# A change to a kernel

A Trainium2 kernel in raw Bass. Each change is traced through the code before it is run; then its result is given, and at the end why.

## The inputs

From the reference program:

~~~python
kernel_name = 'mk_adaln_d1_jaxref_r8_b2a806'
~~~

The reference program's inputs, by name, type and shape:

~~~text
L0_attn_hidden_states: float32 [2, 512, 512]
L0_attn_Wq: float32 [512, 4096]
L0_attn_bq: float32 [4096]
L0_attn_Wk: float32 [512, 1024]
L0_attn_bk: float32 [1024]
L0_attn_Wv: float32 [512, 1024]
L0_attn_bv: float32 [1024]
L0_attn_Wo: float32 [4096, 512]
L0_attn_bo: float32 [512]
L0_ffn_gate_w: float32 [8, 512]
L0_ffn_base_w: float32 [512, 512]
L0_ffn_base_b: float32 [512]
L0_ffn_lora_A: float32 [8, 16, 512]
L0_ffn_lora_B: float32 [8, 512, 16]
L0_c: float32 [2, 512]
L0_wmod: float32 [512, 3072]
~~~

## The kernel

This version passes the check below. Parts that the changes do not touch are left out, as marked.

~~~python
from contextlib import ExitStack
import concourse.bass as bass
from concourse import mybir
B, S, HID = 2, 512, 512
H, G, D = 32, 8, 128
R = H // G
P = 128
KT = HID // P
NT = S // P
E, RANK = 8, 16
EPS = 1e-5
SCALE = float(D) ** -0.5
MASKED = -(2.0 ** 127)
SLOTS = B * NT
TRI = [0, 1, 3, 6, 10]
ITEMS = 2 + R
ROPES = 1 + R
K_, V_ = 0, 2
QS = [1, 3, 4, 5]
LORA_PAD = 256
NM = B * NT
V2 = [2, 3, 4, 5]
SPLIT_AT = {(0, 0): [0, 1], (0, 3): [2], (1, 0): [3, 4, 5]}
FILLS = [(1, 0, 3), (1, 0, 3), (2, 1, 2, 3), (2, 1, 1, 1, 3)]
WO_ORDER = [0, 3, 1, 2]
WO_POOL = 1
F32 = mybir.dt.float32
F32R = mybir.dt.float32r
U32 = mybir.dt.uint32
ALU = mybir.AluOpType
ACT = mybir.ActivationFunctionType
def adaln_block(nc, x, Wq, Wk, Wv, Wo, bq, bk, bv, bo, gateT, baseT, base_b, loraAT, loraB, c, wmod,
                consts, iota8, out):
    ctx = ExitStack()
    with ctx:
        def sb(name, shape, dt=F32, stack=ctx):
            return stack.enter_context(nc.sbuf_tensor(name, shape, dt))
        def sem(name):
            return ctx.enter_context(nc.semaphore(name))
# ... lines 40 to 46 left out
        siluT = sb("siluT", [P, KT, B])
# ... lines 48 to 66 left out
        PS = [ctx.enter_context(nc.psum_tensor(f"bank{k}", [P, 512], F32)) for k in range(8)]
        s_bank = [PS[0], PS[1], PS[2], PS[0]]
        pt_bank = [PS[3], PS[4]]
        ctx_bank = PS[5]
        A_, B_ = PS[6], PS[7]
# ... lines 72 to 74 left out
        s_wm = [sem(f"s_wm{k}") for k in range(2)]
        s_rawk, s_rawv, s_rawq, s_rawo = sem("s_rawk"), sem("s_rawv"), sem("s_rawq"), sem("s_rawo")
        s_expc, s_silu = sem("s_expc"), sem("s_silu")
        s_modp, s_mod = sem("s_modp"), sem("s_mod")
        s_half, s_var, s_rstd = sem("s_half"), sem("s_var"), sem("s_rstd")
        s_dve = sem("s_dve")
        s_xn, s_xnT, s_ht, s_hhi, s_hlo = sem("s_xn"), sem("s_xnT"), sem("s_ht"), sem("s_hhi"), sem("s_hlo")
# ... lines 82 to 87 left out
        s_ctx, s_ctxhi, s_ctxlo, s_o, s_acc = sem("s_ctx"), sem("s_ctxhi"), sem("s_ctxlo"), sem("s_o"), sem("s_acc")
        t_x = [sem(f"t_x{m}") for m in range(NM)]
        t_wm = [sem(f"t_wm{v}") for v in V2]
# ... lines 91 to 100 left out
        with ExitStack() as attn:
# ... lines 102 to 108 left out
            rawo = sb("rawo", [P, R, HID], F32, attn)
# ... lines 110 to 114 left out
            prob = [sb("prob0", [P, R, 3 * P], F32, attn), sb("prob1", [P, R, 4 * P], F32, attn)]
            pthi = sb("pthi", [P, NT, R * P], F32R, attn)
            ptlo = sb("ptlo", [P, NT, R * P], F32R, attn)
            ctxhi = sb("ctxhi", [P, R * P], F32R, attn)
            ctxlo = sb("ctxlo", [P, R * P], F32R, attn)
            ropeA = sb("ropeA", [P, 2, S], F32, attn)
            ropeB = sb("ropeB", [P, 2, S], F32, attn)
            ht = prob[0][:, :, :].rearrange("p a n -> p (a n)").rearrange("p (a n) -> p a n", n=S)
            HT = 3
            def flat(buf):
                return buf.rearrange("p a n -> p (a n)")
            baser = rawq
            base = {"hi": hThi[:, :, 0:HID], "lo": hTlo[:, :, 0:HID]}
            lar = rawo[:, 0, :].rearrange("p (t n) -> p t n", t=KT)
            la = {"hi": hThi[:, :, S:S + LORA_PAD], "lo": hTlo[:, :, S:S + LORA_PAD]}
            lbr = rawo[:, 1, :]
            lb = {hl: flat(wqkv[hl][:, V_, :, :]) for hl in ("hi", "lo")}
            xs = [rawo[:, 2, :], rawo[:, 3, :], rawq[:, 2, :], rawq[:, 3, :],
                  rawo[:, 0, :], rawo[:, 1, :], rawo[:, 2, :], rawo[:, 3, :]]
# ... lines 134 to 139 left out
            RING = len(ring)
            def h2(m):
                return ring[m % RING].rearrange("p (f n) -> p f n", f=KT)
            def h2s(hl, m):
                return wqkv[hl][:, (K_, QS[0], QS[2], QS[3])[m % RING], :, :]
            def lw(m):
                return rawq[:, 1, (m % 2) * P:(m % 2 + 1) * P]
            def lws(hl, m):
                return wqkv[hl][:, QS[1], m % 2, :]
# ... lines 149 to 153 left out
            def raw_item(k):
                if k == K_:
                    return rawk[:, :, :]
                if k == V_:
                    return rawv[:, :, :]
                return rawq[:, :, QS.index(k) * P:(QS.index(k) + 1) * P]
            def wait_raw(eng, g, k):
                eng.wait_ge(s_rawk if k == K_ else s_rawv if k == V_ else s_rawq, 16 * g + 16)
            def slot(g, b, i):
                return g * SLOTS + (NT * b + i)
            def unit(g, b):
                return g * B + b
            def pts(g, b, i):
                return g * (2 * TRI[NT]) + (b * TRI[NT] + TRI[i])
            def following(g, b, i):
                i += 1
                if i == NT:
                    i, b = 0, b + 1
                if b == B:
                    b, g = 0, g + 1
                return g, b, i
            def ahead(g, b, i, last):
                if last and b == 1:
                    return [], B_
                if i == NT - 1:
                    return ([] if last else [(g + 1, b, K_, A_), (g + 1, b, QS[0], B_)]), A_
                gn, bn = (g, 1) if b == 0 else (g + 1, 0)
                return {0: ([(gn, bn, V_, B_)], A_),
                        1: ([(gn, bn, QS[1], B_)], A_),
                        2: ([(gn, bn, QS[2], B_), (gn, bn, QS[3], A_)], B_)}[i]
            def late(g, b, i, last):
                if i == 0 and not (last and b == 1):
                    return ((g, 1) if b == 0 else (g + 1, 0)) + (QS[0],)
                if i == 3 and not (last and b == 1):
                    return ((g, 1) if b == 0 else (g + 1, 0)) + (QS[3],)
                return None
            def last_group(g):
                return isinstance(g, int) and g == G - 1
            def bc_before(b, i):
                return min(max(NT * b + i - 1, 0), 2 * B)
            def rope_no(k):
                return 0 if k == K_ else 1 + QS.index(k)
            def parity(b, r):
                return (b * ROPES + r) % 2
            main = attn.enter_context(nc.Block())
            @main.sync
            def _(sp):
                xv = x.rearrange("b (t p) n -> b p t n", p=P)
                sp.dma_start(cT[:, :, :], c.rearrange("b (p t) -> p b t", t=KT)).then_inc(s_c, 16)
                wms = wmod.rearrange("(p t) n -> p t n", t=KT)
                sp.dma_start(rawo[:, :, :], wms[:, :, 0:HID]).then_inc(s_wm[0], 16)
                for h, half_ in enumerate((ropeA, ropeB)):
                    sp.dma_start(half_[:, :, :], wms[:, 2 * h:2 * h + 2, HID:2 * HID]).then_inc(s_wm[1], 16)
                sp.dma_start(acc[:, 0:NT, :], xv[0]).then_inc(s_x[0], 16)
                sp.dma_start(const[:, 3 * S:], consts[:, 3 * S:]).then_inc(s_ident, 16)
                sp.dma_start(bq_sb[:, :], bq).then_inc(s_bias, 16)
                sp.dma_start(bk_sb[:, :], bk).then_inc(s_bias, 16)
                sp.dma_start(bv_sb[:, :], bv).then_inc(s_bias, 16)
                sp.dma_start(rawk[:, :, :], Wk[0]).then_inc(s_rawk, 16)
                sp.dma_start(rawq[:, :, :], Wq[0]).then_inc(s_rawq, 16)
                sp.dma_start(rawv[:, :, :], Wv[0]).then_inc(s_rawv, 16)
                sp.dma_start(acc[:, NT:2 * NT, :], xv[1]).then_inc(s_x[1], 16)
                sp.dma_start(const[:, 0:3 * S], consts[:, 0:3 * S]).then_inc(s_const, 16)
                for k, v in enumerate(V2):
                    sp.wait_ge(s_modp, k + 1)
                    sp.dma_start(rawo[:, :, :], wms[:, :, v * HID:(v + 1) * HID]).then_inc(t_wm[k], 16)
                sp.wait_ge(s_modp, len(V2) + 1)
                sp.dma_start(rawo[:, :, :], Wo[0]).then_inc(s_rawo, 16)
                sp.wait_ge(s_xnT, B * KT)
                for t in range(B * NT):
                    sp.dma_start(acc[:, t, :], bo.broadcast_to([P, HID])).then_inc(s_bo, 16)
                def loads(g):
                    sp.wait_ge(s_wlo, g * ITEMS + ITEMS)
                    sp.dma_start(rawk[:, :, :], Wk[bass.ds(g + 1, 1)]).then_inc(s_rawk, 16)
                    sp.dma_start(rawv[:, :, :], Wv[bass.ds(g + 1, 1)]).then_inc(s_rawv, 16)
                    sp.dma_start(rawq[:, :, :], Wq[bass.ds(g + 1, 1)]).then_inc(s_rawq, 16)
                    sp.wait_ge(s_wolo, g * (R - 1) + (R - 1))
                    sp.wait_ge(s_wolo_pool, g + 1)
                    sp.dma_start(rawo[:, :, :], Wo[bass.ds(g + 1, 1)]).then_inc(s_rawo, 16)
                with sp.Fori(0, G - 1) as g:
                    loads(g)
# ... lines 235 to 237 left out
                def x_load(m):
                    sp.dma_start(xs[m], xt[m]).then_inc(t_x[m], 16)
# ... lines 240 to 250 left out
                x_load(2)
                sp.dma_start(bb, base_b.broadcast_to([P, HID])).then_inc(t_bb, 16)
                x_load(3)
                sp.wait_ge(t_lalo, 1)
# ... lines 255 to 268 left out
            def _(pe):
                def three(out, whi, wlo, xhi, xlo, start, stop):
                    nc.tensor.matmul(out, whi, xhi, start=start, stop=False)
                    nc.tensor.matmul(out, whi, xlo, start=False, stop=False)
                    return nc.tensor.matmul(out, wlo, xhi, start=False, stop=stop)
                def project(g, b, k, bank, tiles=range(KT)):
                    if tiles[0] == 0:
                        pe.wait_ge(s_wlo, g * ITEMS + (k + 1))
                    for t in tiles:
                        last = three(bank[:, :], wqkv["hi"][:, k, t, :], wqkv["lo"][:, k, t, :],
                                     hThi[:, t, b * S:(b + 1) * S], hTlo[:, t, b * S:(b + 1) * S],
                                     t == 0, t == KT - 1)
                    if tiles[-1] == KT - 1:
                        last.then_inc(s_proj, 1)
                def turn_v(g, b):
                    pe.wait_ge(s_vt, unit(g, b) + 1)
                    for t in range(NT):
                        last = nc.tensor.transpose(pt_bank[1][:, t * P:(t + 1) * P], vt[:, t * P:(t + 1) * P], ident)
                    last.then_inc(s_vtr, 1)
                def scores(g, b, i, h, first=False):
                    n = slot(g, b, i)
                    if i == 0:
                        pe.wait_ge(s_qklo, unit(g, b) * ROPES + (h + 2))
                    if last_group(g) and h == 1 and bc_before(b, i - 1):
                        pe.wait_ge(t_bcd, bc_before(b, i - 1))
                    if not first or h == 3:
                        pe.wait_ge(s_exp, {0: n * R, 1: n * R - 2, 2: n * R - 1, 3: n * R + 1}[h])
                    w = max(2, i + 1) * P
                    q = slice(i * P, (i + 1) * P)
                    three(s_bank[h][:, 0:w], qkhi[:, b, 1 + h, q], qklo[:, b, 1 + h, q],
                          qkhi[:, b, 0, 0:w], qklo[:, b, 0, 0:w], True, True).then_inc(s_scores, 1)
                def turn(g, b, i, j):
                    if j == 0:
                        pe.wait_ge(s_prob, slot(g, b, i) * R + R)
                    if j == 1 and i == 1 and vt_ahead:
                        pe.wait_ge(s_vlo, unit(g, b) + 2)
                    if j >= 2:
                        pe.wait_ge(s_ptlo, pts(g, b, i) + (j - 1))
                    for h in range(R):
                        last = nc.tensor.transpose(pt_bank[j % 2][:, h * P:(h + 1) * P],
                                                   prob[i % 2][:, h, j * P:(j + 1) * P], ident)
                    last.then_inc(s_pt, 1)
                def values(g, b, i, tiles):
                    if last_group(g) and b == 1 and tiles[0] == 0:
                        pe.wait_ge(t_h, KT * (i + 1))
                    for j in tiles:
                        pe.wait_ge(s_ptlo, pts(g, b, i) + (j + 1))
                        last = three(ctx_bank[:, :], vhi[:, b, j, :], vlo[:, b, j, :],
                                     pthi[:, j, :], ptlo[:, j, :], j == 0, j == i)
                    if tiles[-1] == i:
                        last.then_inc(s_ctx, 1)
                def output(g, b, i, bank):
                    pe.wait_ge(s_ctxlo, slot(g, b, i) + 1)
                    for h in range(R):
                        if (b, i) == (0, 0):
                            if h == WO_ORDER[WO_POOL]:
                                pe.wait_ge(s_wolo_pool, g + 1)
                            else:
                                k = WO_ORDER.index(h)
                                pe.wait_ge(s_wolo, g * (R - 1) + (k + 1 if k < WO_POOL else k))
                        last = three(bank[:, :], ctxhi[:, h * P:(h + 1) * P], ctxlo[:, h * P:(h + 1) * P],
                                     wo["hi"][:, h, :], wo["lo"][:, h, :], h == 0, h == R - 1)
                    last.then_inc(s_o, 1)
                def bank_free(g, b, i, what):
                    n, ropes = slot(g, b, i), (unit(g, b) + 1) * ROPES
                    if what == "out":
                        if i <= 1 or (b == 1 and not items):
                            pe.wait_ge(s_acc, n + 1)
                        elif i == 2:
                            pe.wait_ge(s_rope, ropes + 4)
                        else:
                            pe.wait_ge(s_rope, ropes + (ROPES + 1 if items else ROPES))
                    elif what == V_:
                        pe.wait_ge(s_rope, ropes + 2)
                    elif what == QS[1]:
                        pe.wait_ge(s_vt, unit(g, b) + 2)
                    elif what == QS[2]:
                        pe.wait_ge(s_rope, ropes + 3)
                    elif what == K_:
                        pe.wait_ge(s_rope, ropes + 5)
                    else:
                        pe.wait_ge(s_acc, n + 1)
                def vector(v, src):
                    nonlocal last
                    for f in range(KT):
                        for t in range(KT):
                            last = nc.tensor.matmul(modp[:, (v * KT + f) * B:(v * KT + f + 1) * B],
                                                    src(t)[:, f * P:(f + 1) * P], siluT[:, t, :],
                                                    start=t == 0, stop=t == KT - 1)
                last = None
                pe.wait_ge(s_silu, 1)
                for v, src in ((0, lambda t: rawo[:, t, :]), (1, lambda t: (ropeA, ropeB)[t // 2][:, t % 2, :])):
                    pe.wait_ge(s_wm[v], 16 if v == 0 else 32)
                    vector(v, src)
                last.then_inc(s_modp, 1)
                def next_vector(v):
                    pe.wait_ge(t_wm[v - 2], 16)
                    vector(v, lambda t: rawo[:, t, :])
                    last.then_inc(s_modp, 1)
                pe.wait_ge(s_ident, 16)
                def turn_x(b):
                    for f in range(KT):
                        m = b * KT + f
                        if f == 0:
                            pe.wait_ge(s_xn, (b + 1) * NT)
                        if m >= 4:
                            pe.wait_ge(s_ht, m - 3)
                        for t in range(NT):
                            src = (prob[1] if b == 0 else acc)[:, b * NT + t, f * P:(f + 1) * P]
                            last = nc.tensor.transpose(PS[m % 4][:, t * P:(t + 1) * P], src, ident)
                        last.then_inc(s_xnT, 1)
                turn_x(0)
                pe.wait_ge(s_mod, 1)
                next_vector(2)
                pe.wait_ge(s_hlo, KT)
                project(0, 0, K_, A_)
                project(0, 0, QS[0], B_)
                turn_x(1)
                next_vector(3)
                pe.wait_ge(s_rope, 1)
                project(0, 0, V_, A_)
                pe.wait_ge(s_rope, 2)
                project(0, 0, QS[1], B_)
                next_vector(4)
                pe.wait_ge(s_vt, 1)
                project(0, 0, QS[2], A_)
                pe.wait_ge(s_rope, 3)
                project(0, 0, QS[3], B_)
                turn_v(0, 0)
                next_vector(5)
                pe.wait_ge(s_hlo, 2 * KT)
                pe.wait_ge(s_rope, 4)
                project(0, 1, K_, A_)
                pe.wait_ge(s_rope, 5)
                project(0, 1, QS[0], B_)
                for h in range(R):
                    scores(0, 0, 0, h, first=True)
                pe.wait_ge(t_mod, 1)
                def broadcast(b, i):
                    pe.wait_ge(s_exp, (slot(G - 1, b, i) + 1) * R + 2)
                    pe.wait_ge(t_ncol, bc_before(b, i) + 1)
                    for f in range(KT):
                        last = nc.tensor.matmul(bc_bank[:, f * P:(f + 1) * P], ncol[:, f, :], ident,
                                                start=True, stop=True)
                    last.then_inc(t_bc, 1)
                def turn_rows(m):
                    pe.wait_ge(t_xn, m + 1)
                    for f in range(KT):
                        last = nc.tensor.transpose(xT_bank[m][:, f * P:(f + 1) * P],
                                                   xs[m][:, f * P:(f + 1) * P], ident)
                    last.then_inc(t_xT, 1)
                def low_rank(m):
                    if m == 0:
                        pe.wait_ge(t_gw, 32)
                        pe.wait_ge(s_acc, slot(G - 1, 1, 0) + 1)
                    elif m < NT:
                        pe.wait_ge(t_prod, m)
# ... lines 426 to 440 left out
                def turn_low(m):
                    pe.wait_ge(t_lw, m + 1)
                    nc.tensor.transpose(low_bank[m][:, 3 * P:4 * P], lw(m), ident).then_inc(t_lwT, 1)
                def linear(m):
                    if m == 0:
                        pe.wait_ge(t_baselo, KT)
                    if m < NT:
                        pe.wait_ge(t_lwlo, m + 1)
                    elif m > NT:
                        pe.wait_ge(t_prod, m - 1)
                    else:
                        pe.wait_ge(s_acc, G * SLOTS + 1)
                    for t in range(KT):
                        three(y_bank[m][:, :], h2s("hi", m)[:, t, :], h2s("lo", m)[:, t, :],
                              base["hi"][:, t, :], base["lo"][:, t, :], t == 0, False)
                def experts(m):
                    if m == 0:
                        pe.wait_ge(t_lblo, 1)
                    pe.wait_ge(t_lwlo, m + 1)
                    three(y_bank[m][:, :], lws("hi", m), lws("lo", m), lb["hi"], lb["lo"], False, True)\
                        .then_inc(t_y, 1)
                def slots(g, b, i, last):
# ... lines 463 to 469 left out
                    def fill(n):
                        for item, t in parts[:n]:
                            if t == 0:
                                bank_free(g, b, i, item[2])
                            project(*item, range(t, t + 1))
                        del parts[:n]
                    def fill_rows(step, m):
                        if second and m >= 0:
                            step(m)
                    def score(h):
                        if more:
                            scores(*nxt, h)
# ... lines 482 to 499 left out
                    values(g, b, i, range(0, min(i + 1, 2)))
                    fill_rows(experts, i - 1)
                    if i >= 2:
                        fill(FILLS[i][-2])
                        values(g, b, i, range(2, i + 1))
                    fill(FILLS[i][-1])
                    fill_rows(low_rank, i)
                    bank_free(g, b, i, "out")
                    if last and (b == 1 or i == NT - 1):
                        pe.wait_ge(s_ctxlo, slot(g, b, i) + 1)
                        turn_rows(0 if b == 0 else i + 1)
                    output(g, b, i, obank)
                    if items and items[0][2] == V_:
                        turn_v(items[0][0], items[0][1])
                    if last and bc_before(*following(g, b, i)[1:]) > bc_before(b, i) and more:
                        broadcast(b, i)
                items, vt_ahead = [], True
                with pe.Fori(0, G - 1) as g:
                    for b in range(B):
# ... lines 519 to 540 left out
            def _(act):
                def whi(g, k):
                    wait_raw(act, g, k)
                    nc.scalar.activation(wqkv["hi"][:, k, :, :], raw_item(k), ACT.Copy).then_inc(s_whi, 1)
                def qk_high(g, b, k):
                    r = rope_no(k)
                    act.wait_ge(s_rot, unit(g, b) * ROPES + (r + 1))
                    nc.scalar.activation(qkhi[:, b, r, :], ropeA[:, parity(b, r), :], ACT.Copy).then_inc(s_qkhi, 1)
                def v_copy(g, b):
                    act.wait_ge(s_proj, unit(g, b) * ITEMS + (V_ + 1))
                    nc.scalar.activation(vt[:, :], A_[:, :] if prologue else B_[:, :], ACT.Identity,
                                         bias=bv_sb[:, bass.ds(g, 1)]).then_inc(s_vt, 1)
                def v_high(g, b):
                    act.wait_ge(s_vtr, unit(g, b) + 1)
                    nc.scalar.activation(vhi[:, b, :, :], pt_bank[1][:, :].rearrange("p (t d) -> p t d", t=NT),
                                         ACT.Copy).then_inc(s_vhi, 1)
                def exponent(g, b, i, h):
                    act.wait_ge(s_negmax, slot(g, b, i) * R + (h + 1))
                    nc.scalar.activation(prob[i % 2][:, h, 0:(i + 1) * P], s_bank[h][:, 0:(i + 1) * P], ACT.Exp,
                                         bias=negmax[:, i % 2, h:h + 1], scale=-1.0,
                                         accum_out=rowsum[:, i % 2, h:h + 1]).then_inc(s_exp, 1)
                def pt_high(g, b, i, j):
                    act.wait_ge(s_pt, pts(g, b, i) + (j + 1))
                    nc.scalar.activation(pthi[:, j, :], pt_bank[j % 2][:, :], ACT.Copy).then_inc(s_pthi, 1)
                def base_high(t):
                    act.wait_ge(t_base, 16)
                    nc.scalar.activation(base["hi"][:, t, :], baser[:, t, :], ACT.Copy).then_inc(t_basehi, 1)
                def modulate_rows(m):
# ... lines 569 to 584 left out
                    if m >= RING:
                        act.wait_ge(t_y, m - RING + 1)
                    nc.scalar.activation(h2s("hi", m), h2(m), ACT.Copy).then_inc(t_hhi, 1)
                def gate_exp(m):
                    act.wait_ge(t_diff, m + 1)
                    nc.scalar.activation(small[:, 1:2], small[:, 0:1], ACT.Exp).then_inc(t_e, 1)
                def low_high(m):
                    act.wait_ge(t_lwT, m + 1)
                    nc.scalar.activation(lws("hi", m), low_bank[m][:, 3 * P:4 * P], ACT.Copy).then_inc(t_lwhi, 1)
                act.wait_ge(s_c, 16)
                nc.scalar.activation(siluT[:, :, :], cT[:, :, :].rearrange("p b t -> p t b"), ACT.Exp, scale=-1.0)\
# ... lines 596 to 600 left out
                def modulate(b):
                    act.wait_ge(s_mod, 1)
                    for m in range(b * KT, (b + 1) * KT):
                        if m >= HT:
                            act.wait_ge(s_hlo, m - HT + 1)
                        act.wait_ge(s_xnT, m + 1)
                        nc.scalar.activation(ht[:, m % HT, :], PS[m % 4][:, :], ACT.Identity,
                                             bias=modT[:, 0, m % KT, b:b + 1], scale=modT[:, 1, m % KT, b:b + 1])\
                            .then_inc(s_ht, 1)
# ... lines 610 to 621 left out
                def slots(g, b, i, last):
                    items, _ = ahead(g, b, i, last)
                    nxt = following(g, b, i)
                    more = not (last and (b, i) == (B - 1, NT - 1))
                    left = late(g, b, i, last)
                    second = last and b == 1
                    def exp(h):
                        if more:
                            exponent(*nxt, h)
                    def ctx_high():
                        act.wait_ge(s_ctx, slot(g, b, i) + 1)
                        nc.scalar.activation(ctxhi[:, :], ctx_bank[:, :], ACT.Copy).then_inc(s_ctxhi, 1)
                    def wo_high(h):
                        if (b, i) == (0, 0):
                            if h == WO_ORDER[0]:
                                act.wait_ge(s_rawo, 16 * g + 16)
                                act.wait_ge(s_acc, g * SLOTS + 1)
                            nc.scalar.activation(wo["hi"][:, h, :], rawo[:, h, :], ACT.Copy).then_inc(s_wohi, 1)
                    if left:
                        qk_high(*left)
                    exp(0)
# ... lines 643 to 660 left out
                    def next_weights():
                        for k in ([] if last else SPLIT_AT.get((b, i), [])):
                            act.wait_ge(s_proj, g * (2 * ITEMS) + (ITEMS + k + 1))
                            whi(g + 1, k)
# ... lines 665 to 674 left out
                    if last and (b, i) == (0, 3):
                        act.wait_ge(s_proj, G * B * ITEMS)
                        act.wait_ge(t_la, 16)
                        nc.scalar.activation(la["hi"][:, :, 0:P], lar, ACT.Copy).then_inc(t_lahi, 1)
                        act.wait_ge(t_lb, 16)
                        nc.scalar.activation(lb["hi"], lbr, ACT.Copy).then_inc(t_lbhi, 1)
                        modulate_rows(0)
                    if second:
# ... lines 683 to 706 left out
                def wlow(g, k):
                    pool.wait_ge(s_whi, g * ITEMS + (k + 1))
                    nc.gpsimd.tensor_tensor(wqkv["lo"][:, k, :, :], raw_item(k),
                                            wqkv["hi"][:, k, :, :].bitcast(F32), ALU.subtract).then_inc(s_wlo, 1)
                def rotate(g, b, k):
                    r = rope_no(k)
                    q = parity(b, r)
                    pool.wait_ge(s_rope, unit(g, b) * ROPES + (r + 1))
                    nc.gpsimd.tensor_tensor(ropeA[:, q, :], ropeA[:, q, :], ropeB[:, q, :], ALU.add).then_inc(s_rot, 1)
                def qk_low(g, b, k):
                    r = rope_no(k)
                    pool.wait_ge(s_qkhi, unit(g, b) * ROPES + (r + 1))
                    nc.gpsimd.tensor_tensor(qklo[:, b, r, :], ropeA[:, parity(b, r), :],
                                            qkhi[:, b, r, :].bitcast(F32), ALU.subtract).then_inc(s_qklo, 1)
                def normalise(g, b, i, h):
                    if h % 2 == 0:
                        pool.wait_ge(s_rinv, slot(g, b, i) * 2 + (h // 2 + 1))
                    p = prob[i % 2][:, h, 0:(i + 1) * P]
                    nc.gpsimd.tensor_tensor(p, p, rinv[:, i % 2, h:h + 1].to_broadcast([P, (i + 1) * P]),
                                            ALU.mult).then_inc(s_prob, 1)
                def deviation(b):
                    pool.wait_ge(s_var, b + 1)
                    cols = slice(b * NT, (b + 1) * NT)
                    nc.gpsimd.tensor_tensor(rstd[:, cols], var[:, cols], half[:, cols], ALU.pow).then_inc(s_rstd, 1)
                chain = [0]
                def link(ins):
                    chain[0] += 1
                    ins.then_inc(t_pool, 1)
                    pool.wait_ge(t_pool, chain[0])
                def gated(m):
                    a = acc[:, m, :]
                    pool.wait_ge(s_acc, slot(G - 1, m // NT, m % NT) + 2)
                    pool.wait_ge(t_bcd, m // NT + 1)
                    link(nc.gpsimd.tensor_tensor(a, a, ga_rows[m // NT], ALU.mult))
                    pool.wait_ge(t_x[m], 16)
                    nc.gpsimd.tensor_tensor(a, a, xs[m], ALU.add).then_inc(t_gated, 1)
                def deviation_rows(m):
                    pool.wait_ge(t_var, m + 1)
                    nc.gpsimd.tensor_tensor(rstd[:, m:m + 1], var[:, m:m + 1], half[:, m:m + 1], ALU.pow)\
                        .then_inc(t_rstd, 1)
                def add_bias(m):
                    pool.wait_ge(t_gbb, m // NT + 1)
                    pool.wait_ge(t_xn, m + 1)
                    link(nc.gpsimd.tensor_tensor(acc[:, m, :], acc[:, m, :], gbb[m // NT], ALU.add))
                def finish(m):
                    pool.wait_ge(t_prod, m + 1)
                    nc.gpsimd.tensor_tensor(acc[:, m, :], acc[:, m, :], ring[m % RING], ALU.add).then_inc(t_out, 1)
# ... lines 754 to 824 left out
            def _(dve):
                chain = [0]
                def link(ins):
                    chain[0] += 1
                    ins.then_inc(s_dve, 1)
                    dve.wait_ge(s_dve, chain[0])
# ... lines 831 to 849 left out
                def v_low(g, b):
                    dve.wait_ge(s_vhi, unit(g, b) + 1)
                    nc.vector.tensor_tensor(vlo[:, b, :, :], pt_bank[1][:, :].rearrange("p (t d) -> p t d", t=NT),
                                            vhi[:, b, :, :].bitcast(F32), ALU.subtract).then_inc(s_vlo, 1)
                def maximum(g, b, i, h):
                    w = (i + 1) * P
                    dve.wait_ge(s_scores, slot(g, b, i) * R + (h + 1))
                    dve.nop(nofuse=True)
                    nc.vector.tensor_tensor_reduce(out=s_bank[h][:, 0:w], in0=s_bank[h][:, 0:w], in1=mask[:, S - w:S],
                                                   scale=-SCALE, scalar=3.0e38, op0=ALU.add, op1=ALU.min,
                                                   accum_out=negmax[:, i % 2, h:h + 1]).then_inc(s_negmax, 1)
                def invert(g, b, i, pair):
                    dve.wait_ge(s_exp, slot(g, b, i) * R + (2 * pair + 2))
                    nc.vector.reciprocal(rinv[:, i % 2, 2 * pair:2 * pair + 2],
                                         rowsum[:, i % 2, 2 * pair:2 * pair + 2]).then_inc(s_rinv, 1)
                def pt_low(g, b, i, j):
                    dve.wait_ge(s_pthi, pts(g, b, i) + (j + 1))
                    nc.vector.tensor_tensor(ptlo[:, j, :], pt_bank[j % 2][:, :], pthi[:, j, :].bitcast(F32),
                                            ALU.subtract).then_inc(s_ptlo, 1)
                def copy_vectors():
                    dve.wait_ge(s_modp, len(V2) + 1)
                    link(nc.vector.tensor_copy(modT[:, 2:6, :, :].rearrange("p v f b -> p (v f b)"),
                                               modp[:, 2 * KT * B:6 * KT * B]))
                    nc.vector.tensor_scalar(modT[:, 4, :, :], modT[:, 4, :, :], 1.0, None, ALU.add).then_inc(t_mod, 1)
                    for v in (2, 5):
                        m = modT[:, v, :, :].rearrange("p f b -> p (f b)")
                        s, n = neg[:, 0, :], neg[:, 1, :]
                        link(nc.vector.tensor_scalar(s, m, 0.0, 2.0, ALU.is_ge, ALU.mult))
                        link(nc.vector.tensor_scalar(s, s, -1.0, None, ALU.add))
                        link(nc.vector.tensor_tensor(n, s, m, ALU.mult))
                        link(nc.vector.tensor_scalar(n, n, 0.25, None, ALU.max))
                        link(nc.vector.tensor_tensor(m, s, n, ALU.mult))
                def repeat(k):
                    nc.vector.tensor_copy(ncol, modT[:, (2, 5)[k // B], :, k % B:k % B + 1].to_broadcast([P, KT, P]))\
                        .then_inc(t_ncol, 1)
                def copy_row(k):
                    dve.wait_ge(t_bc, k + 1)
                    nc.vector.tensor_copy((ga_rows + gb_rows)[k], bc_bank[:, :]).then_inc(t_bcd, 1)
                def bias_row(b):
                    dve.wait_ge(t_bb, 16)
                    nc.vector.tensor_tensor(gbb[b], bb, gb_rows[b], ALU.mult).then_inc(t_gbb, 1)
                def base_low(t):
                    dve.wait_ge(t_basehi, t + 1)
                    nc.vector.tensor_tensor(base["lo"][:, t, :], baser[:, t, :], base["hi"][:, t, :].bitcast(F32),
                                            ALU.subtract).then_inc(t_baselo, 1)
                def row_stats(m):
                    dve.wait_ge(t_gated, m + 1)
                    link(nc.vector.bn_stats(stats[:, m, :], acc[:, m, :]))
                    link(nc.vector.bn_aggr(mv[:, m, :], stats[:, m, :]))
                    nc.vector.tensor_scalar(var[:, m:m + 1], mv[:, m, 1:2], EPS, None, ALU.add).then_inc(t_var, 1)
                def norm_rows(m):
                    dve.wait_ge(t_rstd, m + 1)
                    nc.vector.tensor_scalar(xs[m], acc[:, m, :], mv[:, m, 0:1], rstd[:, m:m + 1],
                                            ALU.subtract, ALU.mult).then_inc(t_xn, 1)
                def rows_low(m):
                    dve.wait_ge(t_hhi, m + 1)
                    nc.vector.tensor_tensor(h2s("lo", m), h2(m), h2s("hi", m).bitcast(F32),
                                            ALU.subtract).then_inc(t_hlo, 1)
                def route(m):
                    dve.wait_ge(t_low, m + 1)
                    if m == 0:
                        dve.wait_ge(t_gw, 32)
                    logits = low_bank[m][:, LORA_PAD:LORA_PAD + E]
                    link(nc.vector.max(top[:, :], logits))
                    link(nc.vector.max_index(topi[:, :], top[:, :], logits))
                    link(nc.vector.tensor_copy(small[:, 4:6], topi[:, 0:2]))
                    nc.vector.tensor_tensor(small[:, 0:1], top[:, 1:2], top[:, 0:1], ALU.subtract).then_inc(t_diff, 1)
                def weigh(m):
                    dve.wait_ge(t_e, m + 1)
# ... lines 919 to 932 left out
                def low_low(m):
                    dve.wait_ge(t_lwhi, m + 1)
                    nc.vector.tensor_tensor(lws("lo", m), low_bank[m][:, 3 * P:4 * P], lws("hi", m).bitcast(F32),
                                            ALU.subtract).then_inc(t_lwlo, 1)
                def gate_product(m):
                    dve.wait_ge(t_y, m + 1)
                    nc.vector.tensor_tensor(ring[m % RING], y_bank[m][:, :], gb_rows[m // NT], ALU.mult)\
                        .then_inc(t_prod, 1)
# ... lines 941 to 945 left out
                def statistics(b):
                    dve.wait_ge(s_x[b], 16)
                    for t in range(b * NT, (b + 1) * NT):
                        last = nc.vector.bn_stats(stats[:, t, :], acc[:, t, :])
                    link(last)
                def layer_norm(b):
                    tiles = range(b * NT, (b + 1) * NT)
                    for t in tiles:
                        last = nc.vector.bn_aggr(mv[:, t, :], stats[:, t, :])
                    link(last)
                    nc.vector.tensor_scalar(var[:, b * NT:(b + 1) * NT], mv[:, b * NT:(b + 1) * NT, 1],
                                            EPS, None, ALU.add).then_inc(s_var, 1)
                    dve.wait_ge(s_rstd, b + 1)
                    for t in tiles:
                        dst = (prob[1] if b == 0 else acc)[:, t, :]
                        nc.vector.tensor_scalar(dst, acc[:, t, :], mv[:, t, 0:1], rstd[:, t:t + 1],
                                                ALU.subtract, ALU.mult).then_inc(s_xn, 1)
                def split_input(b):
                    for m in range(b * KT, (b + 1) * KT):
                        dve.wait_ge(s_ht, m + 1)
                        cols = slice(b * S, (b + 1) * S)
                        nc.vector.tensor_copy(hThi[:, m % KT, cols], ht[:, m % HT, :]).then_inc(s_hhi, 1)
                        dve.wait_ge(s_hhi, m + 1)
                        nc.vector.tensor_tensor(hTlo[:, m % KT, cols], ht[:, m % HT, :],
                                                hThi[:, m % KT, cols].bitcast(F32), ALU.subtract).then_inc(s_hlo, 1)
                statistics(0)
                layer_norm(0)
                dve.wait_ge(s_modp, 1)
                nc.vector.tensor_copy(modT[:, 0, :, :].rearrange("p f b -> p (f b)"), modp[:, 0:KT * B])
                nc.vector.tensor_scalar(modT[:, 1, :, :].rearrange("p f b -> p (f b)"), modp[:, KT * B:2 * KT * B],
                                        1.0, None, ALU.add).then_inc(s_mod, 1)
                for k in range(ITEMS):
                    dve.wait_ge(s_whi, k + 1)
                    nc.vector.tensor_tensor(wqkv["lo"][:, k, :, :], raw_item(k), wqkv["hi"][:, k, :, :].bitcast(F32),
                                            ALU.subtract).then_inc(s_wlo, 1)
                split_input(0)
                statistics(1)
# ... lines 983 to 1001 left out
                def slots(g, b, i, last):
                    items, obank = ahead(g, b, i, last)
                    nxt = following(g, b, i)
                    more = not (last and (b, i) == (B - 1, NT - 1))
                    def top(h):
                        if more:
                            maximum(*nxt, h)
                            if h == 3:
                                invert(*nxt, 1)
                    def ctx_low():
                        dve.wait_ge(s_ctxhi, slot(g, b, i) + 1)
                        nc.vector.tensor_tensor(ctxlo[:, :], ctx_bank[:, :], ctxhi[:, :].bitcast(F32),
                                                ALU.subtract).then_inc(s_ctxlo, 1)
                    def wo_low(k):
                        h = WO_ORDER[k]
                        if (b, i) == (0, 0):
                            dve.wait_ge(s_wohi, g * R + (k + 1))
                            nc.vector.tensor_tensor(wo["lo"][:, h, :], rawo[:, h, :], wo["hi"][:, h, :].bitcast(F32),
                                                    ALU.subtract).then_inc(s_wolo, 1)
                    top(0)
                    top(1)
                    pt_low(g, b, i, 0)
# ... lines 1024 to 1063 left out
                    if last and b == 1:
                        rows_low(i + 1)
                    dve.wait_ge(s_o, slot(g, b, i) + 1)
                    a = acc[:, b * NT + i, :]
                    nc.vector.tensor_tensor(a, obank[:, :], a, ALU.add).then_inc(s_acc, 1)
# ... lines 1069 to 1114 left out
def kernel(**inputs):
# ... lines 1116 to 1128 left out
    def by_group(w, n):
        return w.reshape(KT, P, G, n).transpose(2, 1, 0, 3)
# ... lines 1131 to 1142 left out
    for name, v in arrays.items():
        v = np.ascontiguousarray(v)
        data[f"in_{name}"] = v
        args.append(nc.dram_tensor(f"in_{name}", v.shape, mybir.dt.from_np(v.dtype), kind="ExternalInput").ap())
    out = nc.dram_tensor("out", (B, S, HID), F32, kind="ExternalOutput").ap()
# ... lines 1148 to 1151 left out
~~~

## The check

Each version is built for the chip and then run in the instruction-level simulator with its race detector on. The run must end, and the outputs must be finite and agree with the reference within bounds. A version can fail by a data race, a semaphore race, a deadlock, NaN or inf, wrong values, a read of memory that it has not written, or a refusal by the build. The simulator fills memory that was never written with NaN and refuses most reads of bytes that still belong to an earlier tile.

## Change 1, to the kernel above

~~~diff
--- before.py
+++ after.py
@@ -21,9 +21,10 @@
 NM = B * NT
 V2 = [2, 3, 4, 5]
 SPLIT_AT = {(0, 0): [0, 1], (0, 3): [2], (1, 0): [3, 4, 5]}
-FILLS = [(1, 0, 3), (1, 0, 3), (2, 1, 2, 3), (2, 1, 1, 1, 3)]
+FILLS = [(1, 1, 2), (1, 1, 2), (2, 1, 2, 3), (2, 1, 1, 1, 3)]
 WO_ORDER = [0, 3, 1, 2]
 WO_POOL = 1
+CTX_HALVES = [slice(0, 2 * P), slice(2 * P, 4 * P)]
 F32 = mybir.dt.float32
 F32R = mybir.dt.float32r
 U32 = mybir.dt.uint32
@@ -121,6 +122,9 @@
             ropeB = sb("ropeB", [P, 2, S], F32, attn)
             ht = prob[0][:, :, :].rearrange("p a n -> p (a n)").rearrange("p (a n) -> p a n", n=S)
             HT = 3
+            halves = [ropeA[:, :, :], ropeB[:, :, :]]
+            wmt = {0: [rawo[:, :, :]], 1: halves, 2: [rawo[:, :, :]], 3: halves, 4: [rawo[:, :, :]],
+                   5: [prob[1][:, :, :]]}
             def flat(buf):
                 return buf.rearrange("p a n -> p (a n)")
             baser = rawq
@@ -202,8 +206,8 @@
                 sp.dma_start(cT[:, :, :], c.rearrange("b (p t) -> p b t", t=KT)).then_inc(s_c, 16)
                 wms = wmod.rearrange("(p t) n -> p t n", t=KT)
                 sp.dma_start(rawo[:, :, :], wms[:, :, 0:HID]).then_inc(s_wm[0], 16)
-                for h, half_ in enumerate((ropeA, ropeB)):
-                    sp.dma_start(half_[:, :, :], wms[:, 2 * h:2 * h + 2, HID:2 * HID]).then_inc(s_wm[1], 16)
+                for h, part in enumerate(wmt[1]):
+                    sp.dma_start(part, wms[:, 2 * h:2 * h + 2, HID:2 * HID]).then_inc(s_wm[1], 16)
                 sp.dma_start(acc[:, 0:NT, :], xv[0]).then_inc(s_x[0], 16)
                 sp.dma_start(const[:, 3 * S:], consts[:, 3 * S:]).then_inc(s_ident, 16)
                 sp.dma_start(bq_sb[:, :], bq).then_inc(s_bias, 16)
@@ -212,12 +216,23 @@
                 sp.dma_start(rawk[:, :, :], Wk[0]).then_inc(s_rawk, 16)
                 sp.dma_start(rawq[:, :, :], Wq[0]).then_inc(s_rawq, 16)
                 sp.dma_start(rawv[:, :, :], Wv[0]).then_inc(s_rawv, 16)
+                def wm_load(v, dst):
+                    t = 0
+                    for part in dst:
+                        n = part.shape[1]
+                        sp.dma_start(part, wms[:, t:t + n, v * HID:(v + 1) * HID]).then_inc(t_wm[v - 2], 16)
+                        t += n
+                sp.wait_ge(s_modp, 1)
+                wm_load(2, wmt[2])
                 sp.dma_start(acc[:, NT:2 * NT, :], xv[1]).then_inc(s_x[1], 16)
+                sp.wait_ge(s_modp, 2)
+                wm_load(3, wmt[3])
                 sp.dma_start(const[:, 0:3 * S], consts[:, 0:3 * S]).then_inc(s_const, 16)
-                for k, v in enumerate(V2):
-                    sp.wait_ge(s_modp, k + 1)
-                    sp.dma_start(rawo[:, :, :], wms[:, :, v * HID:(v + 1) * HID]).then_inc(t_wm[k], 16)
-                sp.wait_ge(s_modp, len(V2) + 1)
+                sp.wait_ge(s_xnT, KT)
+                wm_load(5, wmt[5])
+                sp.wait_ge(s_modp, 3)
+                wm_load(4, wmt[4])
+                sp.wait_ge(s_modp, 5)
                 sp.dma_start(rawo[:, :, :], Wo[0]).then_inc(s_rawo, 16)
                 sp.wait_ge(s_xnT, B * KT)
                 for t in range(B * NT):
@@ -318,8 +333,9 @@
                     if tiles[-1] == i:
                         last.then_inc(s_ctx, 1)
                 def output(g, b, i, bank):
-                    pe.wait_ge(s_ctxlo, slot(g, b, i) + 1)
                     for h in range(R):
+                        if h % 2 == 0:
+                            pe.wait_ge(s_ctxlo, slot(g, b, i) * 2 + (h // 2 + 1))
                         if (b, i) == (0, 0):
                             if h == WO_ORDER[WO_POOL]:
                                 pe.wait_ge(s_wolo_pool, g + 1)
@@ -348,23 +364,18 @@
                         pe.wait_ge(s_rope, ropes + 5)
                     else:
                         pe.wait_ge(s_acc, n + 1)
-                def vector(v, src):
-                    nonlocal last
+                def vector(v):
+                    pe.wait_ge(s_wm[v] if v < 2 else t_wm[v - 2], 16 * len(wmt[v]))
+                    each = KT // len(wmt[v])
                     for f in range(KT):
                         for t in range(KT):
                             last = nc.tensor.matmul(modp[:, (v * KT + f) * B:(v * KT + f + 1) * B],
-                                                    src(t)[:, f * P:(f + 1) * P], siluT[:, t, :],
-                                                    start=t == 0, stop=t == KT - 1)
-                last = None
+                                                    wmt[v][t // each][:, t % each, f * P:(f + 1) * P],
+                                                    siluT[:, t, :], start=t == 0, stop=t == KT - 1)
+                    last.then_inc(s_modp, 1)
                 pe.wait_ge(s_silu, 1)
-                for v, src in ((0, lambda t: rawo[:, t, :]), (1, lambda t: (ropeA, ropeB)[t // 2][:, t % 2, :])):
-                    pe.wait_ge(s_wm[v], 16 if v == 0 else 32)
-                    vector(v, src)
-                last.then_inc(s_modp, 1)
-                def next_vector(v):
-                    pe.wait_ge(t_wm[v - 2], 16)
-                    vector(v, lambda t: rawo[:, t, :])
-                    last.then_inc(s_modp, 1)
+                vector(0)
+                vector(1)
                 pe.wait_ge(s_ident, 16)
                 def turn_x(b):
                     for f in range(KT):
@@ -379,30 +390,31 @@
                         last.then_inc(s_xnT, 1)
                 turn_x(0)
                 pe.wait_ge(s_mod, 1)
-                next_vector(2)
+                vector(2)
+                vector(3)
                 pe.wait_ge(s_hlo, KT)
                 project(0, 0, K_, A_)
                 project(0, 0, QS[0], B_)
                 turn_x(1)
-                next_vector(3)
                 pe.wait_ge(s_rope, 1)
                 project(0, 0, V_, A_)
                 pe.wait_ge(s_rope, 2)
                 project(0, 0, QS[1], B_)
-                next_vector(4)
                 pe.wait_ge(s_vt, 1)
                 project(0, 0, QS[2], A_)
                 pe.wait_ge(s_rope, 3)
                 project(0, 0, QS[3], B_)
                 turn_v(0, 0)
-                next_vector(5)
                 pe.wait_ge(s_hlo, 2 * KT)
                 pe.wait_ge(s_rope, 4)
                 project(0, 1, K_, A_)
                 pe.wait_ge(s_rope, 5)
                 project(0, 1, QS[0], B_)
-                for h in range(R):
+                for h in range(R - 1):
                     scores(0, 0, 0, h, first=True)
+                vector(4)
+                scores(0, 0, 0, R - 1, first=True)
+                vector(5)
                 pe.wait_ge(t_mod, 1)
                 def broadcast(b, i):
                     pe.wait_ge(s_exp, (slot(G - 1, b, i) + 1) * R + 2)
@@ -506,7 +518,7 @@
                     fill_rows(low_rank, i)
                     bank_free(g, b, i, "out")
                     if last and (b == 1 or i == NT - 1):
-                        pe.wait_ge(s_ctxlo, slot(g, b, i) + 1)
+                        pe.wait_ge(s_ctxlo, slot(g, b, i) * 2 + 2)
                         turn_rows(0 if b == 0 else i + 1)
                     output(g, b, i, obank)
                     if items and items[0][2] == V_:
@@ -630,7 +642,8 @@
                             exponent(*nxt, h)
                     def ctx_high():
                         act.wait_ge(s_ctx, slot(g, b, i) + 1)
-                        nc.scalar.activation(ctxhi[:, :], ctx_bank[:, :], ACT.Copy).then_inc(s_ctxhi, 1)
+                        for c in CTX_HALVES:
+                            nc.scalar.activation(ctxhi[:, c], ctx_bank[:, c], ACT.Copy).then_inc(s_ctxhi, 1)
                     def wo_high(h):
                         if (b, i) == (0, 0):
                             if h == WO_ORDER[0]:
@@ -867,7 +880,7 @@
                     nc.vector.tensor_tensor(ptlo[:, j, :], pt_bank[j % 2][:, :], pthi[:, j, :].bitcast(F32),
                                             ALU.subtract).then_inc(s_ptlo, 1)
                 def copy_vectors():
-                    dve.wait_ge(s_modp, len(V2) + 1)
+                    dve.wait_ge(s_modp, 2 + len(V2))
                     link(nc.vector.tensor_copy(modT[:, 2:6, :, :].rearrange("p v f b -> p (v f b)"),
                                                modp[:, 2 * KT * B:6 * KT * B]))
                     nc.vector.tensor_scalar(modT[:, 4, :, :], modT[:, 4, :, :], 1.0, None, ALU.add).then_inc(t_mod, 1)
@@ -970,7 +983,7 @@
                                                 hThi[:, m % KT, cols].bitcast(F32), ALU.subtract).then_inc(s_hlo, 1)
                 statistics(0)
                 layer_norm(0)
-                dve.wait_ge(s_modp, 1)
+                dve.wait_ge(s_modp, 2)
                 nc.vector.tensor_copy(modT[:, 0, :, :].rearrange("p f b -> p (f b)"), modp[:, 0:KT * B])
                 nc.vector.tensor_scalar(modT[:, 1, :, :].rearrange("p f b -> p (f b)"), modp[:, KT * B:2 * KT * B],
                                         1.0, None, ALU.add).then_inc(s_mod, 1)
@@ -1009,9 +1022,10 @@
                             if h == 3:
                                 invert(*nxt, 1)
                     def ctx_low():
-                        dve.wait_ge(s_ctxhi, slot(g, b, i) + 1)
-                        nc.vector.tensor_tensor(ctxlo[:, :], ctx_bank[:, :], ctxhi[:, :].bitcast(F32),
-                                                ALU.subtract).then_inc(s_ctxlo, 1)
+                        for k, c in enumerate(CTX_HALVES):
+                            dve.wait_ge(s_ctxhi, slot(g, b, i) * 2 + (k + 1))
+                            nc.vector.tensor_tensor(ctxlo[:, c], ctx_bank[:, c], ctxhi[:, c].bitcast(F32),
+                                                    ALU.subtract).then_inc(s_ctxlo, 1)
                     def wo_low(k):
                         h = WO_ORDER[k]
                         if (b, i) == (0, 0):
~~~

### Trace

1. Hunks in the diff's order.
- Constants: `FILLS[0]` and `FILLS[1]` go from (1, 0, 3) to (1, 1, 2); `CTX_HALVES` is two 256-column slices.
- `halves` and `wmt` name the staging buffers for six modulation matrices: `rawo`, `ropeA`/`ropeB`, `prob[1]`.
- SP: the v=1 load loops over `wmt[1]`. `wm_load` issues v=2, 3, 5, 4 under waits on `s_modp` and `s_xnT`.
- PE: `output` waits on `s_ctxlo` per pair of heads. `vector` does its own wait and increments `s_modp` each time. v=3 moves before the first projection; v=4 and v=5 move around the last opening score.
- PE before `turn_rows`: wait value 2n+2.
- ACT and DVE: ctx high and low parts go in halves over `ctx_bank` = PS[5].
- DVE: `s_modp` waits become 6 and 2.

2. Do the fills still cover every tile? V_ at i=0 and QS[1] at i=1 each have four tiles, and 1+1+2 = 1+0+3 = 4. Entries for i=2 and i=3 sum to 8. `fill` waits for the bank only at t == 0, and the first count is still 1. Tile order stays 0, 1, 2, 3. The calls using the early entries are left out; the old sum of 4 needs entries 0 and -1 only, so whether entry 1 is consumed cannot be closed from the printed lines. The i=2 tuple (2, 1, 2, 3) needs entry 1 to reach 8, which makes a common call for it likely.

3. Do the `s_modp` counts agree? `vector(0)` gives 1, `vector(1)` 2, v=2 3, v=3 4, v=4 5, v=5 6. The early DVE copy waits for 2, and `copy_vectors` waits for 2+4 = 6. SP reuses `rawo` for v=2 at 1, after v=0 was read; the ropes for v=3 at 2; `rawo` for v=4 at 3; `rawo` for Wo at 5, after v=4. All match.

4. Do the DMA waits match? `wmt[3]` has two parts, each adding 16 to `t_wm[1]`; `vector(3)` waits for 32 with `each` = 2, so t=0,1 read `ropeA` and t=2,3 `ropeB`. v=0, 2, 4 and 5 have one part, 16, `each` = 4. Each semaphore is waited on at its full total, so the Trainium skill's warning about two DMAs sharing one semaphore does not bite. `prob[1]` is [128, 4, 512], exactly wms[:, 0:4, 512 columns].

5. Is `prob[1]` free for v=5? `layer_norm(0)` writes it and `turn_x(0)` reads it. `sp.wait_ge(s_xnT, KT)` needs four increments, each on the last transpose of a block, so the reads are over. `turn_x(1)` and `layer_norm(1)` use `acc`. `ht` lies in `prob[0]`. The next printed writer is `exponent(0,0,1,h)`, whose `s_negmax` needs scores issued after `vector(5)`; PE matmuls complete in program order. Closed.

6. Are the ropes free for v=3? The load waits for `vector(1)`. The rope computation itself is left out, but it consumes projected banks, and the first projection now follows `vector(3)` on PE. `last.then_inc(s_proj, 1)` in that projection therefore implies the v=3 reads are done. `rotate` follows `s_rope`. Closed as far as printed.

7. Does anything overwrite modp now that v=4 and v=5 come later? Its declaration is left out. The passing order overwrote PS[0..3] in `turn_x(1)`, PS[4] in `turn_v`, and A_/B_ in projections between vectors whose results were copied together at the end, so only PS[5] can hold it. The opening scores use PS[0], PS[1], PS[2], PS[0]. `values` writes PS[5] only after `pe.wait_ge(t_mod, 1)`, and the linked copy finishes before `t_mod` rises. Each group runs start to stop without interleaving, so `first_mm` clearing other bits harms nothing.

8. Can the start hang? SP reaches v=2 after `vector(0)`; v=3 after `vector(1)`; x[1] and const are issued by then. v=5 needs `turn_x(0)`, which needs `s_ident`, issued earlier, and `s_xn`. v=4 needs `vector(2)`. None waits on a later load. `scores(0,0,0,3)` waits for `s_exp` >= 1, hence for the DVE's first maximum. If `copy_vectors` came before that maximum, the DVE would wait for 6 while PE stands at 5: a hang. The DVE prologue is left out, so the placement is not shown. PE's wait for `t_mod` after all opening scores fits a call after the maxima but does not prove it. This stays open.

9. Wo now loads after `vector(4)`. The printed user, `wo_high`, is in `slots` at (0, 0) and waits `16 * g + 16`. SP then loads `bo` into `acc` after `s_xnT` 8. No printed prologue wait needs either.

10. Ctx counts: slot n, ACT raises `s_ctxhi` to 2n+1 and 2n+2; the DVE waits for the same and raises `s_ctxlo`. For n=0, head 0 waits 1 and head 2 waits 2; for n=5, 11 and 12; for the last slot, n=63, 127 and 128. Heads 0 and 1 use columns 0:256, heads 2 and 3 256:512. All halves match.

11. Are buffers reused safely? Next `values` writes PS[5] after `output` has waited for 2n+2, so both DVE reads are complete, and the ACT reads before them. Next `ctx_high` needs a new `s_ctx`, behind `output` on PE, so `ctxhi` is free; `ctxlo` follows the same chain. Closed.

12. Do the halves collide on PS[5]? After the first ACT half, `s_ctxhi` = 2n+1 lets the DVE read columns 0:256 while ACT's second activation reads 256:512 of the same bank and all quadrants. Nothing orders these two reads. The Trainium skill's page "PSUM — Partial Sum Buffer" says reads by ScalarE and VectorE of one bank × quadrant at once raise PSUM_COLLISION, even at disjoint columns. On silicon this is a real hazard. No bytes are written by either access, though, so an ordinary race between a write and another access does not exist here. Whether the simulator flags two reads is not shown.

13. The passing version ran the two reads in order, high then low over the whole bank. So this overlap is new and cannot lean on earlier success; it is the riskiest access of the change.

14. Operands: DVE takes one PSUM and one SBUF input, output `ctxlo` as before; ACT reads PSUM and writes SBUF. PE reads SBUF fp32 in `vector`. No space grows. Legal.

15. Weighing: counts, staging buffers and reuse all close. The riskiest write, v=5 into `prob[1]`, is closed by `sp.wait_ge(s_xnT, KT)`. Left open are the read-against-read bank overlap, which a simulator comparing reads and writes would accept, the hidden place of `copy_vectors`, and whether entry 1 of `FILLS` is consumed. The forecast is a pass, with a bank conflict as the main alternative and a hang behind it.

Verdict before the run: it passes the check (chance of passing: 62 in 100).

### Result

The version failed with a data race.

~~~text
PsumBankConflict: PSUM bank conflict (core 0): DVE READ(bank5) and the earlier Activation READ(bank5) both use PSUM bank 5, partitions 0-31, and nothing orders them: the earlier instruction is Activation instruction #36 and engine DVE is only synchronized with Activation instructions through #35.
Prior Instruction I-2303 : ACT Activation out=[dt.float32r@ctxhi_set+256:[[512, 128], [1, 256]]] in=[dt.float32@bank5_set+256:[[512, 128], [1, 256]], 0, 1, 0] func=ActivationFunctionType.Copy  update:S[s_ctxhi]++1
Current Instruction I-3568 : DVE TensorTensor wait:S[s_ctxhi]>=R[DVE_tmp_3565] out=[dt.float32r@ctxlo_set:[[512, 128], [1, 256]]] in=[dt.float32@bank5_set:[[512, 128], [1, 256]], dt.float32@ctxhi_set:[[512, 128], [1, 256]]] op=AluOpType.subtract  update:S[s_ctxlo]++1
~~~

## Trying a fix

Step 12 found this fault: Activation #36 is the upper `ctxhi` half, and DVE, synchronized through #35, reads `bank5`. The repair must order both ACT reads before the first DVE read; a hoisted wait for 2n+2 does so and keeps `s_ctxlo` in halves for PE.

~~~diff
--- before.py
+++ after.py
@@ -1023,6 +1023,6 @@
                                 invert(*nxt, 1)
                     def ctx_low():
-                        for k, c in enumerate(CTX_HALVES):
-                            dve.wait_ge(s_ctxhi, slot(g, b, i) * 2 + (k + 1))
+                        dve.wait_ge(s_ctxhi, slot(g, b, i) * 2 + 2)
+                        for c in CTX_HALVES:
                             nc.vector.tensor_tensor(ctxlo[:, c], ctx_bank[:, c], ctxhi[:, c].bitcast(F32),
                                                     ALU.subtract).then_inc(s_ctxlo, 1)
~~~

For slot n, ACT raises `s_ctxhi` to 2n+2 only after both reads of `bank5`, so neither DVE half can meet one. ACT needs nothing from this DVE step, so no cycle is added, and `s_ctxlo` still rises to 2n+1 and 2n+2. PE rewrites the bank behind its wait for 2n+2. Reaching a context copy also shows that `t_mod` rose, which removes the startup hang. The remaining risk is a later fault in left-out lines. Chance of passing: 87 in 100.

The patched version passed the check.

The run confirms, in the simulator and not on a chip, that one wait for 2n+2 before both DVE reads cures the fault. It gives up only the overlap of ACT's upper half with DVE's lower half, which the bank rule forbids. `s_ctxlo` still rises in halves. In the printed lines the two ACT halves now serve no separate wait, so merging them in `ctx_high` was another place to mend. The try's "must" was too strong: a wait that held ACT's upper half until the DVE's lower half was complete would also keep the two reads apart.

## Why change 1 failed

The deciding rule is on the Trainium skill's page "PSUM — Partial Sum Buffer": two engines may not use one bank × 32-partition quadrant at once, reads against reads and disjoint columns included. Before the change, one whole-bank activation and the DVE's wait for `slot(g, b, i) + 1` kept the reads apart.

A chip could be harmed too, whenever the reads overlap in time: the page measured collisions on 20 of 20 executes.

The trace in hindsight. Step 12 found the pair and cited the right rule, then discounted it: "an ordinary race between a write and another access does not exist here". Step 15 turned that into "a simulator comparing reads and writes would accept". Such a comparison was assumed; the check counts two engines' use of a bank apart from the bytes. Step 13 had even named the order that was lost.

Step 8 left a possible hang over `copy_vectors`, and step 2 left open whether the middle entries of `FILLS` are consumed. The patched version keeps both places unchanged and passes the check, so neither is a fault there under the simulator. The recounted values for `s_ctxlo`, 11 and 12 for n=5 and 127 and 128 for n=63, hold.

To carry over. When work on one PSUM bank is split into column pieces and shared piecewise between two engines, check every pair of accesses, one from each engine, to the same bank × quadrant: one of the two must be complete before the other starts, even if both only read disjoint columns.
